# A change to a kernel

A Trainium2 kernel in Tile for eight cores. Each change is traced through the code before it is run; then its result is given, and at the end why.

## The inputs

From the reference program:

~~~python
kernel_name = 'mk_conv_seq_d1_conv_nchw512_be1c3b'
_drawn_inputs = setup_float32
def setup_float32(seed: int = 0):
    np.random.seed(seed)
    _w = jnp.asarray
    def _rec_inputs():
        import jax
        import jax.numpy as jnp
        _gk = jax.random.key(0)
        x = 7.22e-05 + 1 * jax.random.normal(jax.random.fold_in(_gk, 1), (16, 512, 32, 32), jnp.float32)
        return x
    x = _rec_inputs()
    def _L0_conv_setup():
        import jax, jax.numpy as jnp
        import numpy as np
        EPS_W = 0.0001
        EPS_PIX = 1e-08
        B_CONTRIB = 0.3
        def normalize_weight(w, eps=EPS_W):
            O = w.shape[0]
            fan_in = w.size // O
            wf = w.reshape(O, fan_in)
            n = jnp.linalg.norm(wf, axis=1, keepdims=True)
            alpha = np.float32(np.sqrt(1.0 / fan_in, dtype=np.float32))
            return (wf / (eps + alpha * n)).reshape(w.shape)
        def pixnorm(x, eps=EPS_PIX):
            return x / jnp.sqrt(jnp.mean(x * x, axis=-1, keepdims=True) + eps)
        key = jax.random.key(0)
        k1, k2, k3 = jax.random.split(key, 3)
        B, C, H, W = (16, 512, 32, 32)
        x = jax.random.normal(k1, (B, C, H, W), dtype=jnp.float32)
        w_proj = jax.random.normal(k2, (3 * C, C, 1, 1), dtype=jnp.float32)
        w_out = jax.random.normal(k3, (C, C, 1, 1), dtype=jnp.float32)
        return {'x': x, 'w_proj': w_proj, 'w_out': w_out}
    _L0_conv_all = _L0_conv_setup()
    _L0_conv_in = {k: v for k, v in _L0_conv_all.items() if k in ('w_proj', 'w_out', )}
    del _L0_conv_all
    return {
        "x": x,
        "L0_conv_w_proj": _L0_conv_in["w_proj"],
        "L0_conv_w_out": _L0_conv_in["w_out"],
    }
def setup_float32(seed=0):
    import zlib
    import numpy as np
    out = dict(_drawn_inputs(seed))
    spreads = {}
    factors = {}
    for name, (base, spread) in spreads.items():
        noise = np.random.default_rng([zlib.crc32(name.encode()), seed]).standard_normal(out[name].shape)
        drawn = base * np.exp(spread * noise) if base else spread * noise
        out[name] = jnp.asarray(drawn.astype(out[name].dtype))
    for name, factor in factors.items():
        out[name] = (out[name] * factor).astype(out[name].dtype)
    return out
def setup_inputs():
    return {k: jnp.asarray(v).astype(jnp.bfloat16) for k, v in setup_float32(0).items()}
~~~

## The kernel

This version passes the check below.

~~~python
import math
from collections import deque
from concourse import mybir, bass
from concourse.libnrt import PhysicalAddress, get_dma_mask_from_physical, logical_to_physical_core_id
from concourse.masks import make_identity
BF = mybir.dt.bfloat16
F32 = mybir.dt.float32
ACT = mybir.ActivationFunctionType
ALU = mybir.AluOpType
ET = mybir.EngineType
AX = mybir.AxisListType
NB, CT, NP, N = 2, 4, 4, 1024
EPS_W, EPS_PIX, B_C = 1e-4, 1e-8, 0.3
A_C = 1.0 - B_C
DIV = math.sqrt(A_C * A_C + B_C * B_C)
def input_shard_spec():
    return {"x": (("core_a", "core_b", "hbm"), None, None, None)}
def kernel(tc, ins, outs):
    nc = tc.nc
    x, wp, wo, out = ins["x"], ins["L0_conv_w_proj"], ins["L0_conv_w_out"], outs[0]
    PE, V, S, G = nc.tensor, nc.vector, nc.scalar, nc.gpsimd
    xv = x[:, :, :, :].rearrange("b (t p) h w -> b t p (h w)", p=128)
    ov = out[:, :, :, :].rearrange("b (t p) h w -> b t p (h w)", p=128)
    wpv = wp[:, :, :, :].rearrange("(p e t d) c u v -> t e d p (c u v)", p=NP, e=2, t=3, d=64)
    wov = wo[:, :, :, :].rearrange("(t p) c u v -> p t (c u v)", p=128)
    from contextlib import ExitStack
    with ExitStack() as es:
        pool = lambda name, bufs, **k: es.enter_context(tc.tile_pool(name=name, bufs=bufs, **k))
        cp = pool("const", 1)
        dp = pool("dram", 1, space=bass.MemoryType.DRAM)
        wk = pool("work", 2)
        qkp = pool("qk", 3)
        ppool = pool("probs", 2)
        ps_s = pool("ps_s", 3, space=bass.MemoryType.PSUM)
        ps_m = pool("ps_m", 2, space=bass.MemoryType.PSUM)
        land = [[dp.tile([7, CT, 128, 512], BF, name=f"land{b}_{h}") for h in range(2)] for b in range(NB)]
        cc = es.enter_context(tc.collective(
            replica_groups=[list(range(8))],
            shared_outs=[land[b][h][:] for b in range(NB) for h in range(2)], sems=4))
        es.enter_context(tc.manual_schedule(engines={ET.PE}))
        wq = [[cp.tile([128, 512], BF, name=f"w{t}_{p}") for p in range(NP)] for t in range(3)]
        wor = cp.tile([128, CT, 512], BF, name="wor")
        xs = [cp.tile([128, CT, N], BF, name=f"x{b}") for b in range(NB)]
        for t in range(3):
            for e in range(2):
                nc.sync.dma_start(out=wq[t][0][e * 64:e * 64 + 64, :], in_=wpv[t, e][:, 0])
        for c in range(CT):
            nc.scalar.dma_start(out=xs[0][:, c, :], in_=xv[0, c])
        for p in range(1, NP):
            for t in range(3):
                for e in range(2):
                    nc.sync.dma_start(out=wq[t][p][e * 64:e * 64 + 64, :], in_=wpv[t, e][:, p])
        nc.sync.dma_start(out=wor[:], in_=wov)
        for c in range(CT):
            nc.sync.dma_start(out=xs[1][:, c, :], in_=xv[1, c])
        ident = cp.tile([128, 128], BF, name="ident")
        make_identity(nc, ident[:])
        sel = cp.tile([128, 2], BF, name="sel")
        G.memset(sel[:], 0.0)
        G.memset(sel[0:64, 0:1], 1.0 / 64)
        G.memset(sel[64:128, 1:2], 1.0 / 64)
        epsc = cp.tile([128, 1], F32, name="epsc")
        G.memset(epsc[:], EPS_PIX)
        S.preload_act_table_set("natural_log_exp_and_others")
        wnorm = cp.tile([128, 16], F32, name="wnorm")
        wscale = cp.tile([128, 16], F32, name="wscale")
        wT = [[cp.tile([128, CT, 128], BF, name=f"wT{t}_{p}") for p in range(NP)] for t in range(3)]
        woT = [cp.tile([128, CT, 128], BF, name=f"woT{c}") for c in range(CT)]
        def w_norms(srcs, col, mul):
            n = len(srcs)
            for i, s in enumerate(srcs):
                sq = wk.tile([128, 512], BF, name="wsq")
                S.activation(sq[:], s, ACT.Square, accum_out=wnorm[:, col + i:col + i + 1])
            ws_ = wscale[:, col:col + n]
            S.activation(ws_, wnorm[:, col:col + n], ACT.Ln)
            S.activation(ws_, ws_, ACT.Exp, scale=0.5)
            V.tensor_scalar(ws_, ws_, EPS_W * math.sqrt(512.0), 1.0 / mul, op0=ALU.add, op1=ALU.mult)
            V.reciprocal(ws_, ws_)
        def w_transpose(src, col, dst):
            ws = wk.tile([128, 512], BF, name="ws")
            V.tensor_scalar(ws[:], src, wscale[:, col:col + 1], None, op0=ALU.mult)
            pt = ps_m.tile([128, 512], BF, name="pt", tag="mm")
            for c in range(CT):
                PE.transpose(pt[:, c * 128:c * 128 + 128], ws[:, c * 128:c * 128 + 128], ident[:])
            V.tensor_copy(dst[:].rearrange("p a b -> p (a b)"), pt[:])
        qk = {}
        vx = {}
        def proj_half(b, p, t, h):
            def go():
                if h == 0:
                    raw = wk.tile([128, N], BF, name=f"raw{t}")
                    sq = wk.tile([128, N], BF, name=f"sq{t}")
                    nrm = qkp.tile([128, N], BF, name=f"qk{t}")
                    qk[b, p, t] = (raw, sq, nrm)
                raw, sq, nrm = qk[b, p, t]
                pm = ps_m.tile([128, 512], F32, name="pm", tag="mm")
                for c in range(CT):
                    PE.matmul(pm[:], wT[t][p][:, c, :], xs[b][:, c, h * 512:h * 512 + 512],
                              start=c == 0, stop=c == CT - 1)
                sl = slice(h * 512, h * 512 + 512)
                V.tensor_copy(raw[:, sl], pm[:])
                G.tensor_tensor(sq[:, sl], raw[:, sl], raw[:, sl], op=ALU.mult)
            return go
        norms = {}
        def norm_sums(b, p):
            def go():
                pm = ps_m.tile([128, 2, 8, 2], F32, name="pss", tag="mm")
                for t in range(2):
                    sq = qk[b, p, t][1]
                    for i in range(8):
                        PE.matmul(pm[:, t, i, :], sq[:, i * 128:i * 128 + 128], sel[:], start=True, stop=True)
                ms, r = vx[b, p][2], vx[b, p][3]
                V.tensor_copy(ms[:, 0:2], pm[:])
                rl = wk.tile([128, 3, 8, 2], F32, name="lnms")
                S.activation(rl[:], ms[:], ACT.Ln, bias=epsc[:, 0:1])
                S.activation(r[:], rl[:], ACT.Exp, scale=-0.5)
                vr, ve = vx[b, p][:2]
                G.tensor_tensor(ve[:, :, :, 0:64], vr[:].rearrange("p a (e d) -> p a e d", e=2),
                                r[:, 2].unsqueeze(3).to_broadcast([128, 8, 2, 64]), op=ALU.mult)
            return go
        def norm_half(b, p, t, h):
            def go():
                raw, sq, nrm = qk[b, p, t]
                r = vx[b, p][3]
                sl = slice(h * 512, h * 512 + 512)
                pm = ps_m.tile([128, 512], F32, name="pm", tag="mm")
                for i in range(4):
                    for e in range(2):
                        PE.matmul(pm[e * 64:e * 64 + 64, i * 128:i * 128 + 128],
                                  r[:, t, h * 4 + i, e:e + 1].to_broadcast([128, 64]), ident[:],
                                  start=True, stop=True)
                V.tensor_tensor(nrm[:, sl], raw[:, sl], pm[:], op=ALU.mult)
            return go
        def proj_v(b, p, h):
            def go():
                if h == 0:
                    vr = wk.tile([128, 8, 128], BF, name="vr")
                    ve = qkp.tile([128, 8, 2, 65], BF, name="ve")
                    ms = wk.tile([128, 3, 8, 2], F32, name="ms")
                    r = wk.tile([128, 3, 8, 2], BF, name="r")
                    vx[b, p] = (vr, ve, ms, r)
                    G.memset(ve[:, :, :, 64:65], 1.0)
                vr, ve, ms, r = vx[b, p]
                pm = ps_m.tile([128, 512], F32, name="pm", tag="mm")
                for j in range(4):
                    for c in range(CT):
                        tok = (h * 4 + j) * 128
                        PE.matmul(pm[:, j * 128:j * 128 + 128], xs[b][:, c, tok:tok + 128], wT[2][p][:, c, :],
                                  start=c == 0, stop=c == CT - 1)
                vh = vr[:, h * 4:h * 4 + 4, :].rearrange("p a b -> p (a b)")
                V.tensor_copy(vh, pm[:])
                vs = wk.tile([128, 512], BF, name="vs")
                G.tensor_tensor(vs[:], vh, vh, op=ALU.mult)
                V.tensor_reduce(ms[:, 2, h * 4:h * 4 + 4, :], vs[:].rearrange("p (a e d) -> p a e d", d=64, e=2),
                                axis=AX.X, op=ALU.add)
                if h:
                    V.tensor_scalar(ms[:, 2], ms[:, 2], 1.0 / 64, None, op0=ALU.mult)
            return go
        probs = {}
        def window(b, p, j):
            if j == 0:
                probs[b, p] = ppool.tile([128, 8, 2, N], BF, name="P")
            P = probs[b, p]
            q, k = qk[b, p, 0][2], qk[b, p, 1][2]
            tiles = []
            for h in range(2):
                st = ps_s.tile([128, 2, 512], F32, name="st")
                for e in range(2):
                    sl = slice(e * 64, e * 64 + 64)
                    PE.matmul(st[:, e, :], k[sl, j * 128:j * 128 + 128], q[sl, h * 512:h * 512 + 512],
                              start=True, stop=True)
                tiles.append(st)
            for h in range(2):
                S.activation(P[:, j, :, h * 512:h * 512 + 512], tiles[h][:], ACT.Exp, scale=0.125)
        oall = {}
        def av(b, p, e, h):
            def go():
                if (b, p) not in oall:
                    oall[b, p] = wk.tile([128, 8, 128], BF, name="oall")
                P, ve = probs[b, p], vx[b, p][1]
                po = ps_m.tile([128, 4, 65], F32, name="po", tag="mm")
                for i in range(4):
                    for j in range(8):
                        it = (h * 4 + i) * 128
                        PE.matmul(po[:, i, :], P[:, j, e, it:it + 128], ve[:, j, e, :], start=j == 0, stop=j == 7)
                rl = wk.tile([128, 4], F32, name="rl")
                V.reciprocal(rl[:], po[:, :, 64])
                c0 = e * 64
                V.tensor_tensor(oall[b, p][:, h * 4:h * 4 + 4, c0:c0 + 64], po[:, :, 0:64],
                                rl[:].unsqueeze(2).to_broadcast([128, 4, 64]), op=ALU.mult)
            return go
        oT = {}
        def o_transpose(b, p):
            def go():
                oT[b, p] = cp.tile([128, N], BF, name=f"oT{b}_{p}")
                pt = ps_m.tile([128, N], BF, name="pt", tag="mm")
                for i in range(8):
                    PE.transpose(pt[:, i * 128:i * 128 + 128], oall[b, p][:, i, :], ident[:])
                V.tensor_copy(oT[b, p][:], pt[:])
            return go
        ys = {}
        def out_proj(b, h, co):
            def go():
                if co == 0:
                    ys[b, h] = cp.tile([128, CT, 512], BF, name=f"y{b}_{h}")
                pm = ps_m.tile([128, 512], F32, name="pm", tag="mm")
                sl = slice(h * 512, h * 512 + 512)
                for p in range(NP):
                    PE.matmul(pm[:], woT[co][:, p, :], oT[b, p][:, sl], start=p == 0, stop=p == NP - 1)
                V.scalar_tensor_tensor(out=ys[b, h][:, co, :], in0=xs[b][:, co, sl], scalar=A_C / DIV, in1=pm[:],
                                       op0=ALU.mult, op1=ALU.add)
                if co == CT - 1:
                    send(b, h)
            return go
        first = [True]
        def send(b, h):
            y, ld, sem = ys[b, h], land[b][h], cc.sems[b * 2 + h]
            for arm in tc.SwitchCoreId([ET.Pool, ET.SP], n=128):
                r = arm.logical % 8
                if r == 0:
                    if first[0]:
                        cc.wait_entry_barrier(synchronizes=[ld[:]])
                    tot = 0
                    for rr in range(1, 8):
                        ph = logical_to_physical_core_id(arm.logical + rr, 0)
                        tot += get_dma_mask_from_physical(ph, arm.pa.phys).bit_count()
                    cc.wait_inc(sem, tot, acquire=[ld[:]])
                    nc.sync.dma_start(out=ov[b].rearrange("t p f -> p t f")[:, :, h * 512:h * 512 + 512], in_=y[:])
                    for rr in range(1, 8):
                        nc.sync.dma_start(out=ov[2 * rr + b, :, :, h * 512:h * 512 + 512], in_=ld[rr - 1])
                else:
                    pa = PhysicalAddress.from_phys(logical_to_physical_core_id(arm.logical - r, 0))
                    mask = get_dma_mask_from_physical(arm.pa.phys, pa.phys)
                    cc.remote_dma(ld[r - 1].rearrange("t p f -> p t f"), y[:], remote_sem=sem,
                                  pid=pa.pnc, routing_id=pa.rid, dma_engine_mask=mask)
            first[0] = False
        w_norms([wq[t][0][:] for t in range(3)], 0, 1.0)
        for t in range(3):
            w_transpose(wq[t][0][:], t, wT[t][0])
        def qkv(b, p):
            return [proj_half(b, p, 0, 0), proj_half(b, p, 0, 1), proj_half(b, p, 1, 0), proj_half(b, p, 1, 1),
                    proj_v(b, p, 0), proj_v(b, p, 1),
                    norm_sums(b, p), norm_half(b, p, 0, 0), norm_half(b, p, 0, 1), norm_half(b, p, 1, 0), norm_half(b, p, 1, 1)]
        for f in qkv(0, 0):
            f()
        for p in range(1, NP):
            w_norms([wq[t][p][:] for t in range(3)], 3 * p, 1.0)
        w_norms([wor[:, c, :] for c in range(CT)], 12, B_C / DIV)
        pairs = [(b, p) for b in range(NB) for p in range(NP)]
        for n, (b, p) in enumerate(pairs):
            fill = []
            if n + 1 < len(pairs):
                nb_, np_ = pairs[n + 1]
                if nb_ == 0:
                    fill += [lambda t=t: w_transpose(wq[t][np_][:], 3 * np_ + t, wT[t][np_]) for t in range(3)]
                q_ = qkv(nb_, np_)
            else:
                q_ = []
            if n:
                pb, pp = pairs[n - 1]
                a_ = [av(pb, pp, e, h) for e in range(2) for h in range(2)] + [o_transpose(pb, pp)]
            else:
                a_ = []
            while q_ or a_:
                if q_:
                    fill.append(q_.pop(0))
                if a_:
                    fill.append(a_.pop(0))
            if n == 3:
                fill += [lambda c=c: w_transpose(wor[:, c, :], 12 + c, woT[c]) for c in range(CT)]
            if n in (5, 6):
                fill += [out_proj(0, n - 5, co) for co in range(CT)]
            per = len(fill) / 8.0
            done = 0
            for j in range(8):
                window(b, p, j)
                while done < min(len(fill), round(per * (j + 1))):
                    fill[done]()
                    done += 1
        b, p = pairs[-1]
        for e in range(2):
            for h in range(2):
                av(b, p, e, h)()
        o_transpose(b, p)()
        for h in range(2):
            for co in range(CT):
                out_proj(b, h, co)()
~~~

## The check

Each version is built for the chip and then run in the instruction-level simulator with its race detector on. The run must end, and the outputs must be finite and agree with the reference within bounds. A version can fail by a data race, a semaphore race, a deadlock, NaN or inf, wrong values, a read of memory that it has not written, or a refusal by the build. The simulator fills memory that was never written with NaN and refuses most reads of bytes that still belong to an earlier tile. Tile gives a tile its slot at its first write; tiles of one tag take their slots in the order in which the code first writes them, while other ready work may be reordered; a deadlock over slots is found when the kernel is built.

## Change 1, to the kernel above

~~~diff
--- before.py
+++ after.py
@@ -10,6 +10,7 @@
 ET = mybir.EngineType
 AX = mybir.AxisListType
 NB, CT, NP, N = 2, 4, 4, 1024
+WIN = 2
 EPS_W, EPS_PIX, B_C = 1e-4, 1e-8, 0.3
 A_C = 1.0 - B_C
 DIV = math.sqrt(A_C * A_C + B_C * B_C)
@@ -21,7 +22,7 @@
     PE, V, S, G = nc.tensor, nc.vector, nc.scalar, nc.gpsimd
     xv = x[:, :, :, :].rearrange("b (t p) h w -> b t p (h w)", p=128)
     ov = out[:, :, :, :].rearrange("b (t p) h w -> b t p (h w)", p=128)
-    wpv = wp[:, :, :, :].rearrange("(p e t d) c u v -> t e d p (c u v)", p=NP, e=2, t=3, d=64)
+    wpv = wp[:, :, :, :].rearrange("(p e t d) c u v -> e d p t (c u v)", p=NP, e=2, t=3, d=64)
     wov = wo[:, :, :, :].rearrange("(t p) c u v -> p t (c u v)", p=128)
     from contextlib import ExitStack
     with ExitStack() as es:
@@ -29,8 +30,8 @@
         cp = pool("const", 1)
         dp = pool("dram", 1, space=bass.MemoryType.DRAM)
         wk = pool("work", 2)
-        qkp = pool("qk", 3)
-        ppool = pool("probs", 2)
+        qkp = pool("qk", 4)
+        ppool = pool("probs", 3)
         ps_s = pool("ps_s", 3, space=bass.MemoryType.PSUM)
         ps_m = pool("ps_m", 2, space=bass.MemoryType.PSUM)
         land = [[dp.tile([7, CT, 128, 512], BF, name=f"land{b}_{h}") for h in range(2)] for b in range(NB)]
@@ -38,33 +39,26 @@
             replica_groups=[list(range(8))],
             shared_outs=[land[b][h][:] for b in range(NB) for h in range(2)], sems=4))
         es.enter_context(tc.manual_schedule(engines={ET.PE}))
-        wq = [[cp.tile([128, 512], BF, name=f"w{t}_{p}") for p in range(NP)] for t in range(3)]
+        wr = cp.tile([128, NP, 3, 512], BF, name="wr")
         wor = cp.tile([128, CT, 512], BF, name="wor")
         xs = [cp.tile([128, CT, N], BF, name=f"x{b}") for b in range(NB)]
-        for t in range(3):
+        for e, q in ((0, nc.sync), (1, nc.scalar)):
+            q.dma_start(out=wr[e * 64:e * 64 + 64, 0], in_=wpv[e][:, 0])
+        for c in range(0, CT, 2):
+            nc.sync.dma_start(out=xs[0][:, c:c + 2, :], in_=xv[0].rearrange("t p f -> p t f")[:, c:c + 2])
+        for p in range(1, NP):
             for e in range(2):
-                nc.sync.dma_start(out=wq[t][0][e * 64:e * 64 + 64, :], in_=wpv[t, e][:, 0])
-        for c in range(CT):
-            nc.scalar.dma_start(out=xs[0][:, c, :], in_=xv[0, c])
-        for p in range(1, NP):
-            for t in range(3):
-                for e in range(2):
-                    nc.sync.dma_start(out=wq[t][p][e * 64:e * 64 + 64, :], in_=wpv[t, e][:, p])
+                nc.sync.dma_start(out=wr[e * 64:e * 64 + 64, p], in_=wpv[e][:, p])
         nc.sync.dma_start(out=wor[:], in_=wov)
-        for c in range(CT):
-            nc.sync.dma_start(out=xs[1][:, c, :], in_=xv[1, c])
+        nc.sync.dma_start(out=xs[1][:], in_=xv[1].rearrange("t p f -> p t f"))
         ident = cp.tile([128, 128], BF, name="ident")
         make_identity(nc, ident[:])
-        sel = cp.tile([128, 2], BF, name="sel")
-        G.memset(sel[:], 0.0)
-        G.memset(sel[0:64, 0:1], 1.0 / 64)
-        G.memset(sel[64:128, 1:2], 1.0 / 64)
         epsc = cp.tile([128, 1], F32, name="epsc")
         G.memset(epsc[:], EPS_PIX)
         S.preload_act_table_set("natural_log_exp_and_others")
         wnorm = cp.tile([128, 16], F32, name="wnorm")
         wscale = cp.tile([128, 16], F32, name="wscale")
-        wT = [[cp.tile([128, CT, 128], BF, name=f"wT{t}_{p}") for p in range(NP)] for t in range(3)]
+        wT = [cp.tile([128, CT, 384], BF, name=f"wT{p}") for p in range(NP)]
         woT = [cp.tile([128, CT, 128], BF, name=f"woT{c}") for c in range(CT)]
         def w_norms(srcs, col, mul):
             n = len(srcs)
@@ -79,139 +73,95 @@
         def w_transpose(src, col, dst):
             ws = wk.tile([128, 512], BF, name="ws")
             V.tensor_scalar(ws[:], src, wscale[:, col:col + 1], None, op0=ALU.mult)
+            pt = ps_m.tile([128, CT, 128], BF, name="pt", tag="mm")
+            for c in range(CT):
+                PE.transpose(pt[:, c, :], ws[:, c * 128:c * 128 + 128], ident[:])
+            V.tensor_copy(dst, pt[:])
+        qkv = {}
+        def qkv_proj(b, p, g):
+            if g == 0:
+                raw = wk.tile([128, 8, 384], BF, name="raw")
+                ve = qkp.tile([128, 8, 2, 65], BF, name="ve")
+                qkT = qkp.tile([128, 2, N], BF, name="qkT")
+                ms = wk.tile([128, 8, 6], F32, name="ms")
+                r = wk.tile([128, 8, 6], BF, name="r")
+                qkn = wk.tile([128, 8, 256], BF, name="qkn")
+                qkv[b, p] = dict(raw=raw, ve=ve, qkT=qkT, ms=ms, r=r, qkn=qkn)
+                G.memset(ve[:, :, :, 64:65], 1.0)
+            d = qkv[b, p]
+            raw, ms, r = d["raw"], d["ms"], d["r"]
+            for t in (2 * g, 2 * g + 1):
+                pm = ps_m.tile([128, 384], F32, name="pm", tag="mm")
+                for c in range(CT):
+                    PE.matmul(pm[:], xs[b][:, c, t * 128:t * 128 + 128], wT[p][:, c, :], start=c == 0, stop=c == CT - 1)
+                V.tensor_copy(raw[:, t, :], pm[:])
+            two = raw[:, 2 * g:2 * g + 2, :]
+            sq = wk.tile([128, 2, 384], BF, name="sq")
+            G.tensor_tensor(sq[:], two, two, op=ALU.mult)
+            V.tensor_reduce(ms[:, 2 * g:2 * g + 2, :], sq[:].rearrange("p t (s d) -> p t s d", d=64), axis=AX.X, op=ALU.add)
+            if g % 2:
+                hs = slice(2 * g - 2, 2 * g + 2)
+                ln = wk.tile([128, 4, 6], F32, name="ln")
+                S.activation(ln[:], ms[:, hs, :], ACT.Ln, bias=epsc[:, 0:1], scale=1.0 / 64)
+                S.activation(r[:, hs, :], ln[:], ACT.Exp, scale=-0.5)
+                rw = raw[:, hs, :].rearrange("p t (s d) -> p t s d", d=64)
+                G.tensor_tensor(d["qkn"][:, hs, :].rearrange("p t (s d) -> p t s d", d=64), rw[:, :, 0:4, :],
+                                r[:, hs, 0:4].unsqueeze(3).to_broadcast([128, 4, 4, 64]), op=ALU.mult)
+                G.tensor_tensor(d["ve"][:, hs, :, 0:64], rw[:, :, 4:6, :],
+                                r[:, hs, 4:6].unsqueeze(3).to_broadcast([128, 4, 2, 64]), op=ALU.mult)
+        def qkv_transpose(b, p, h):
+            d = qkv[b, p]
+            pt = ps_m.tile([128, 2, 512], BF, name="pt", tag="mm")
+            for s_ in range(2):
+                for i in range(4):
+                    PE.transpose(pt[:, s_, i * 128:i * 128 + 128], d["qkn"][:, h * 4 + i, s_ * 128:s_ * 128 + 128], ident[:])
+            V.tensor_copy(d["qkT"][:, :, h * 512:h * 512 + 512], pt[:])
+        probs = {}
+        def scores(u, j):
+            b, p, h = u
+            if j == 0:
+                probs[u] = ppool.tile([128, 8, 2, 512], BF, name="P")
+            qkT = qkv[b, p]["qkT"]
+            st = ps_s.tile([128, 2, 512], F32, name="st")
+            for e in range(2):
+                sl = slice(e * 64, e * 64 + 64)
+                PE.matmul(st[:, e, :], qkT[sl, 1, j * 128:j * 128 + 128], qkT[sl, 0, h * 512:h * 512 + 512],
+                          start=True, stop=True)
+            return st
+        def exps(u, j, st):
+            S.activation(probs[u][:, j], st[:], ACT.Exp, scale=0.125)
+        oall, oT, ys = {}, {}, {}
+        def av(u, e):
+            b, p, h = u
+            if e == 0:
+                oall[u] = wk.tile([128, 4, 128], BF, name="oall")
+            P, ve = probs[u], qkv[b, p]["ve"]
+            po = ps_m.tile([128, 4, 65], F32, name="po", tag="mm")
+            for i in range(4):
+                for j in range(8):
+                    PE.matmul(po[:, i, :], P[:, j, e, i * 128:i * 128 + 128], ve[:, j, e, :], start=j == 0, stop=j == 7)
+            rl = wk.tile([128, 4], F32, name="rl")
+            V.reciprocal(rl[:], po[:, :, 64])
+            V.tensor_tensor(oall[u][:, :, e * 64:e * 64 + 64], po[:, :, 0:64],
+                            rl[:].unsqueeze(2).to_broadcast([128, 4, 64]), op=ALU.mult)
+        def o_transpose(u):
+            b, p, h = u
+            oT[u] = cp.tile([128, 512], BF, name=f"oT{b}_{p}_{h}")
             pt = ps_m.tile([128, 512], BF, name="pt", tag="mm")
-            for c in range(CT):
-                PE.transpose(pt[:, c * 128:c * 128 + 128], ws[:, c * 128:c * 128 + 128], ident[:])
-            V.tensor_copy(dst[:].rearrange("p a b -> p (a b)"), pt[:])
-        qk = {}
-        vx = {}
-        def proj_half(b, p, t, h):
-            def go():
-                if h == 0:
-                    raw = wk.tile([128, N], BF, name=f"raw{t}")
-                    sq = wk.tile([128, N], BF, name=f"sq{t}")
-                    nrm = qkp.tile([128, N], BF, name=f"qk{t}")
-                    qk[b, p, t] = (raw, sq, nrm)
-                raw, sq, nrm = qk[b, p, t]
-                pm = ps_m.tile([128, 512], F32, name="pm", tag="mm")
-                for c in range(CT):
-                    PE.matmul(pm[:], wT[t][p][:, c, :], xs[b][:, c, h * 512:h * 512 + 512],
-                              start=c == 0, stop=c == CT - 1)
-                sl = slice(h * 512, h * 512 + 512)
-                V.tensor_copy(raw[:, sl], pm[:])
-                G.tensor_tensor(sq[:, sl], raw[:, sl], raw[:, sl], op=ALU.mult)
-            return go
-        norms = {}
-        def norm_sums(b, p):
-            def go():
-                pm = ps_m.tile([128, 2, 8, 2], F32, name="pss", tag="mm")
-                for t in range(2):
-                    sq = qk[b, p, t][1]
-                    for i in range(8):
-                        PE.matmul(pm[:, t, i, :], sq[:, i * 128:i * 128 + 128], sel[:], start=True, stop=True)
-                ms, r = vx[b, p][2], vx[b, p][3]
-                V.tensor_copy(ms[:, 0:2], pm[:])
-                rl = wk.tile([128, 3, 8, 2], F32, name="lnms")
-                S.activation(rl[:], ms[:], ACT.Ln, bias=epsc[:, 0:1])
-                S.activation(r[:], rl[:], ACT.Exp, scale=-0.5)
-                vr, ve = vx[b, p][:2]
-                G.tensor_tensor(ve[:, :, :, 0:64], vr[:].rearrange("p a (e d) -> p a e d", e=2),
-                                r[:, 2].unsqueeze(3).to_broadcast([128, 8, 2, 64]), op=ALU.mult)
-            return go
-        def norm_half(b, p, t, h):
-            def go():
-                raw, sq, nrm = qk[b, p, t]
-                r = vx[b, p][3]
-                sl = slice(h * 512, h * 512 + 512)
-                pm = ps_m.tile([128, 512], F32, name="pm", tag="mm")
-                for i in range(4):
-                    for e in range(2):
-                        PE.matmul(pm[e * 64:e * 64 + 64, i * 128:i * 128 + 128],
-                                  r[:, t, h * 4 + i, e:e + 1].to_broadcast([128, 64]), ident[:],
-                                  start=True, stop=True)
-                V.tensor_tensor(nrm[:, sl], raw[:, sl], pm[:], op=ALU.mult)
-            return go
-        def proj_v(b, p, h):
-            def go():
-                if h == 0:
-                    vr = wk.tile([128, 8, 128], BF, name="vr")
-                    ve = qkp.tile([128, 8, 2, 65], BF, name="ve")
-                    ms = wk.tile([128, 3, 8, 2], F32, name="ms")
-                    r = wk.tile([128, 3, 8, 2], BF, name="r")
-                    vx[b, p] = (vr, ve, ms, r)
-                    G.memset(ve[:, :, :, 64:65], 1.0)
-                vr, ve, ms, r = vx[b, p]
-                pm = ps_m.tile([128, 512], F32, name="pm", tag="mm")
-                for j in range(4):
-                    for c in range(CT):
-                        tok = (h * 4 + j) * 128
-                        PE.matmul(pm[:, j * 128:j * 128 + 128], xs[b][:, c, tok:tok + 128], wT[2][p][:, c, :],
-                                  start=c == 0, stop=c == CT - 1)
-                vh = vr[:, h * 4:h * 4 + 4, :].rearrange("p a b -> p (a b)")
-                V.tensor_copy(vh, pm[:])
-                vs = wk.tile([128, 512], BF, name="vs")
-                G.tensor_tensor(vs[:], vh, vh, op=ALU.mult)
-                V.tensor_reduce(ms[:, 2, h * 4:h * 4 + 4, :], vs[:].rearrange("p (a e d) -> p a e d", d=64, e=2),
-                                axis=AX.X, op=ALU.add)
-                if h:
-                    V.tensor_scalar(ms[:, 2], ms[:, 2], 1.0 / 64, None, op0=ALU.mult)
-            return go
-        probs = {}
-        def window(b, p, j):
-            if j == 0:
-                probs[b, p] = ppool.tile([128, 8, 2, N], BF, name="P")
-            P = probs[b, p]
-            q, k = qk[b, p, 0][2], qk[b, p, 1][2]
-            tiles = []
-            for h in range(2):
-                st = ps_s.tile([128, 2, 512], F32, name="st")
-                for e in range(2):
-                    sl = slice(e * 64, e * 64 + 64)
-                    PE.matmul(st[:, e, :], k[sl, j * 128:j * 128 + 128], q[sl, h * 512:h * 512 + 512],
-                              start=True, stop=True)
-                tiles.append(st)
-            for h in range(2):
-                S.activation(P[:, j, :, h * 512:h * 512 + 512], tiles[h][:], ACT.Exp, scale=0.125)
-        oall = {}
-        def av(b, p, e, h):
-            def go():
-                if (b, p) not in oall:
-                    oall[b, p] = wk.tile([128, 8, 128], BF, name="oall")
-                P, ve = probs[b, p], vx[b, p][1]
-                po = ps_m.tile([128, 4, 65], F32, name="po", tag="mm")
-                for i in range(4):
-                    for j in range(8):
-                        it = (h * 4 + i) * 128
-                        PE.matmul(po[:, i, :], P[:, j, e, it:it + 128], ve[:, j, e, :], start=j == 0, stop=j == 7)
-                rl = wk.tile([128, 4], F32, name="rl")
-                V.reciprocal(rl[:], po[:, :, 64])
-                c0 = e * 64
-                V.tensor_tensor(oall[b, p][:, h * 4:h * 4 + 4, c0:c0 + 64], po[:, :, 0:64],
-                                rl[:].unsqueeze(2).to_broadcast([128, 4, 64]), op=ALU.mult)
-            return go
-        oT = {}
-        def o_transpose(b, p):
-            def go():
-                oT[b, p] = cp.tile([128, N], BF, name=f"oT{b}_{p}")
-                pt = ps_m.tile([128, N], BF, name="pt", tag="mm")
-                for i in range(8):
-                    PE.transpose(pt[:, i * 128:i * 128 + 128], oall[b, p][:, i, :], ident[:])
-                V.tensor_copy(oT[b, p][:], pt[:])
-            return go
-        ys = {}
+            for i in range(4):
+                PE.transpose(pt[:, i * 128:i * 128 + 128], oall[u][:, i, :], ident[:])
+            V.tensor_copy(oT[u][:], pt[:])
         def out_proj(b, h, co):
-            def go():
-                if co == 0:
-                    ys[b, h] = cp.tile([128, CT, 512], BF, name=f"y{b}_{h}")
-                pm = ps_m.tile([128, 512], F32, name="pm", tag="mm")
-                sl = slice(h * 512, h * 512 + 512)
-                for p in range(NP):
-                    PE.matmul(pm[:], woT[co][:, p, :], oT[b, p][:, sl], start=p == 0, stop=p == NP - 1)
-                V.scalar_tensor_tensor(out=ys[b, h][:, co, :], in0=xs[b][:, co, sl], scalar=A_C / DIV, in1=pm[:],
-                                       op0=ALU.mult, op1=ALU.add)
-                if co == CT - 1:
-                    send(b, h)
-            return go
+            if co == 0:
+                ys[b, h] = cp.tile([128, CT, 512], BF, name=f"y{b}_{h}")
+            pm = ps_m.tile([128, 512], F32, name="pm", tag="mm")
+            sl = slice(h * 512, h * 512 + 512)
+            for p in range(NP):
+                PE.matmul(pm[:], woT[co][:, p, :], oT[b, p, h][:], start=p == 0, stop=p == NP - 1)
+            V.scalar_tensor_tensor(out=ys[b, h][:, co, :], in0=xs[b][:, co, sl], scalar=A_C / DIV, in1=pm[:],
+                                   op0=ALU.mult, op1=ALU.add)
+            if co == CT - 1:
+                send(b, h)
         first = [True]
         def send(b, h):
             y, ld, sem = ys[b, h], land[b][h], cc.sems[b * 2 + h]
@@ -234,54 +184,78 @@
                     cc.remote_dma(ld[r - 1].rearrange("t p f -> p t f"), y[:], remote_sem=sem,
                                   pid=pa.pnc, routing_id=pa.rid, dma_engine_mask=mask)
             first[0] = False
-        w_norms([wq[t][0][:] for t in range(3)], 0, 1.0)
-        for t in range(3):
-            w_transpose(wq[t][0][:], t, wT[t][0])
-        def qkv(b, p):
-            return [proj_half(b, p, 0, 0), proj_half(b, p, 0, 1), proj_half(b, p, 1, 0), proj_half(b, p, 1, 1),
-                    proj_v(b, p, 0), proj_v(b, p, 1),
-                    norm_sums(b, p), norm_half(b, p, 0, 0), norm_half(b, p, 0, 1), norm_half(b, p, 1, 0), norm_half(b, p, 1, 1)]
-        for f in qkv(0, 0):
-            f()
-        for p in range(1, NP):
-            w_norms([wq[t][p][:] for t in range(3)], 3 * p, 1.0)
-        w_norms([wor[:, c, :] for c in range(CT)], 12, B_C / DIV)
-        pairs = [(b, p) for b in range(NB) for p in range(NP)]
-        for n, (b, p) in enumerate(pairs):
-            fill = []
-            if n + 1 < len(pairs):
-                nb_, np_ = pairs[n + 1]
-                if nb_ == 0:
-                    fill += [lambda t=t: w_transpose(wq[t][np_][:], 3 * np_ + t, wT[t][np_]) for t in range(3)]
-                q_ = qkv(nb_, np_)
+        units = [(0, p, h) for p in range(NP) for h in range(2)] + [(1, p, h) for h in range(2) for p in range(NP)]
+        done = {}
+        work = []
+        def add(urg, cost, lag, needs, name, emit):
+            work.append((urg, len(work), cost, lag, needs, name, emit))
+        first_use = {}
+        for n, (b, p, h) in enumerate(units):
+            first_use.setdefault((b, p), n)
+        for (b, p), n in first_use.items():
+            if b == 0:
+                for t in range(3):
+                    add(n - 2.0, 300, 900, [], ("w", p, t),
+                        lambda p=p, t=t: w_transpose(wr[:, p, t, :], 3 * p + t, wT[p][:, :, t * 128:t * 128 + 128]))
+            for g in range(4):
+                add(n - 1.5, 1600, 7500, [("w", p, t) for t in range(3)], ("A", b, p, g),
+                    lambda b=b, p=p, g=g: qkv_proj(b, p, g))
+            for h in range(2):
+                add(n - 0.8, 530, 1200, [("A", b, p, 2 * h), ("A", b, p, 2 * h + 1)], ("T", b, p, h),
+                    lambda b=b, p=p, h=h: qkv_transpose(b, p, h))
+        for c in range(CT):
+            add(7.2, 300, 900, [], ("wo", c), lambda c=c: w_transpose(wor[:, c, :], 12 + c, woT[c][:]))
+        for n, u in enumerate(units):
+            b, p, h = u
+            for e in range(2):
+                add(n + 1, 1070, 1200, [("P", u)], ("AV", u, e), lambda u=u, e=e: av(u, e))
+            add(n + 1.3, 270, 900, [("AV", u, 0), ("AV", u, 1)], ("OT", u), lambda u=u: o_transpose(u))
+        for b in range(NB):
+            for h in range(2):
+                last = max(n for n, u in enumerate(units) if u[0] == b and u[2] == h)
+                for co in range(CT):
+                    add(last + 2.5, 1050, 900, [("OT", (b, p, h)) for p in range(NP)] + [("wo", co)], ("Y", b, h, co),
+                        lambda b=b, h=h, co=co: out_proj(b, h, co))
+        work.sort(key=lambda w: w[:2])
+        t, act, free = 0.0, 0.0, [0.0] * 3
+        tiles = deque((u, j) for u in units for j in range(8))
+        while work or tiles:
+            ready = lambda need: all(done.get(x, 1e18) <= t for x in need)
+            if tiles:
+                u, j = tiles[0]
+                b, p, h = u
+                k = units.index(u)
+                need = [("T", b, p, 0), ("T", b, p, 1)] if j == 0 else []
+                if j == 0 and k >= 3:
+                    need += [("AV", units[k - 3], e) for e in range(2)]
+                free.sort()
+                n = min(WIN, 8 - j)
+                if ready(need) and free[n - 1] <= t + 108:
+                    t += 108
+                    sts = []
+                    for i in range(n):
+                        tiles.popleft()
+                        sts.append(scores(u, j + i))
+                        t += 263
+                        act = max(act, t + 350) + 904
+                        free[i] = act + 250
+                    for i in range(n):
+                        exps(u, j + i, sts[i])
+                    t += 108
+                    if j + n == 8:
+                        done["P", u] = act + 300
+                    continue
+            for i, w in enumerate(work):
+                if ready(w[4]):
+                    break
             else:
-                q_ = []
-            if n:
-                pb, pp = pairs[n - 1]
-                a_ = [av(pb, pp, e, h) for e in range(2) for h in range(2)] + [o_transpose(pb, pp)]
-            else:
-                a_ = []
-            while q_ or a_:
-                if q_:
-                    fill.append(q_.pop(0))
-                if a_:
-                    fill.append(a_.pop(0))
-            if n == 3:
-                fill += [lambda c=c: w_transpose(wor[:, c, :], 12 + c, woT[c]) for c in range(CT)]
-            if n in (5, 6):
-                fill += [out_proj(0, n - 5, co) for co in range(CT)]
-            per = len(fill) / 8.0
-            done = 0
-            for j in range(8):
-                window(b, p, j)
-                while done < min(len(fill), round(per * (j + 1))):
-                    fill[done]()
-                    done += 1
-        b, p = pairs[-1]
-        for e in range(2):
-            for h in range(2):
-                av(b, p, e, h)()
-        o_transpose(b, p)()
-        for h in range(2):
-            for co in range(CT):
-                out_proj(b, h, co)()
+                t += 100
+                continue
+            work.pop(i)
+            if w[5][0] == "w" and w[5][2] == 0:
+                w_norms([wr[:, w[5][1], t_, :] for t_ in range(3)], 3 * w[5][1], 1.0)
+            if w[5] == ("wo", 0):
+                w_norms([wor[:, c, :] for c in range(CT)], 12, B_C / DIV)
+            w[6]()
+            t += w[2]
+            done[w[5]] = t + w[3]
~~~

### Trace

1. Hunks in order.
   - `WIN = 2` is new.
   - `wpv` is regrouped to `e d p t (c u v)`.
   - `qkp` goes from 3 to 4 bufs and `ppool` from 2 to 3.
   - One tile `wr` [128,4,3,512] replaces twelve `wq` tiles, with loads on the sync and scalar queues.
   - `xs` loads are merged. `sel` is removed. `wT` becomes one [128,CT,384] tile per p.
   - `w_transpose` takes an AP as `dst`.
   - `qkv_proj`, `qkv_transpose`, `scores`, `exps`, `av`, `o_transpose` and `out_proj` replace the old closures. The tags include raw, ve, qkT, ms, r, qkn, sq, ln, P, oall, rl, st and mm.
   - A host-side list scheduler replaces the fixed fill loop. `send` is untouched.

2. Do the loads match in shape and cover every byte? `wpv[e][:, 0]` has dims d, t, c = [64,3,512], and `wr[e*64:e*64+64, 0]` is [64,3,512]. Both e and p=0..3 are covered. For x, `[:, c:c+2]` with c=0 and 2 gives [128,2,1024] twice. Row (p,e,t,d) lands at partition e*64+d of `wr[:,p,t]`, the same layout as the old `wq[t][p]`. The loads close.

3. Are the weights normalised before use? `w_norms` runs when `w[5][2] == 0`, which is t=0 of each p. The three w items of one p share an urgency and sort by index, so t=0 is first. Columns 3p..3p+2 match `3 * p + t`. For wo, `("wo", 0)` triggers columns 12..15. The tuple fields agree: w[2] cost, w[3] lag, w[4] needs, w[5] name, w[6] emit. Nothing reads `wscale` early.

4. Projection values. The moving operand `wT[p][:, c, :]` is [128,384], with q at 0..127, k at 128..255 and v at 256..383. Each tile t holds 128 tokens on partitions. The PSUM output is 1536 B, inside one bank. Segments s of 64 are q0 q1 k0 k1 v0 v1. `rw[:, :, 0:4, :]` goes to qkn and `4:6` to ve. `scale=1.0 / 64` inside Ln makes the mean and eps is the bias, so r = (mean+eps)^-0.5. At g=1 `hs` is 0..4, and at g=3 it is 4..8; `ms` rows 0..3 come from g=0,1 and rows 4..7 from g=2,3. No row is read unwritten, and the reduce writes fp32.

5. Operands. GpSimd reads only raw, sq, r, qkn and ve, all in SBUF; PSUM is drained by `V.tensor_copy`. The Trainium skill's PSUM page forbids GpSimd there, and no new line breaks it. The broadcast `[128,4,4,64]` keeps three free dims. A 2-byte transpose writes slots in pairs as aligned words; here runs are 128 long from even offsets, so each pair is aligned. `pt` [128,2,512] bf16 is 2048 B, one bank.

6. Scores. `qkT[sl,1,...]` is k and `qkT[sl,0,...]` is q, matching `s_` = 0, 1 over qkn columns 0 and 128. e=0 and e=1 use different row halves but write `st[:, 0]` and `st[:, 1]`, each 2 KiB, so separate banks. PSUM: 3×2 + 2 = 8 banks. Two st are written before their exps and three slots exist, so the first score of each window needs only exps already emitted. Keys of all tokens need both T halves, and `need` lists both at j=0.

7. AV and output. P is [key, j, e, query], `ve` column 64 is set by memset, and `po[:, 0..3, :]` groups run one after another, each with start on its first matmul. Clearing bits in the bank leaves finished groups' data intact. `oT` is per half and `out_proj` reads all four p of `oT[b,p,h]`, gated by all four OT and `wo`.

8. Could the list scheduler emit PE work in an order that starves a slot? Run it.
   - w for p=0 ends at t=900 and is done at 1800; w for p=1 fills up to 1800.
   - A(0,0,0..3) ends at 3400, 5000, 6600 and 8200, done 7500 later.
   - A(0,1,0..2) ends at 13000. T(0,0,0) is ready from 12500 and is emitted. A(0,1,3) ends at 15130, two w items of p=2 follow, and T(0,0,1) is emitted at 15730.
   - The remaining w runs to 17460, when T is done and the first window goes out; t=18202.
   - A(0,2,0) is emitted next, A(0,2,1) after T(0,1,0).

9. qkn has two slots and the third is first written in A(0,2,1): both T(0,0) are already emitted. In general it is enough that T(k) precedes A(k+2,g=1). Even with no windows, A(k+1) takes 6400 and A(k+2,0) brings it to 8000 past A(k,3), more than the 7500 lag, and T sorts earlier. So this holds at every pair. raw's third slot needs only GpSimd reads emitted with A(k).

10. ve and qkT have four slots. Pair (1,0) reuses pair (0,0), whose last readers are AV of unit 1 and scores of unit 1. Continuing: unit 0's P is done at 28375, AV(0) is emitted from 28630, and unit 1's P is done near 37483 just after A(0,3,1). AV(1) follows at 38268 with urgency 2, ahead of A(0,3,2) at 4.5 and A(1,0) at 6.5. So the fifth ve comes after AV(1). A middle case: A(1,1) reuses pair 1 and falls around unit 5, with AV(3) emitted in unit 4. The last, A(1,3), comes in about units 8–9, after AV(7) becomes ready at the end of unit 7. The sum here is approximate, but even an early memset would only hold ve, not the mm tiles, which V drains into raw.

11. P has three slots: `k >= 3` demands AV of unit k-3, both e. oall has two: after AV(k), AV(k+1) costs 2140, over the 1200 lag, so OT(k) precedes AV(k+2). mm tiles are drained by V copies whose inputs precede them.

12. Does the host loop end? If nothing is ready, `t += 100`; every need names an added item, and P names are set at j+n==8. Closures bind by defaults, and `ready` reads the current t. `deque` is already imported.

13. Sends. Urgencies 8.5, 9.5, 13.5 and 17.5 with co in index order keep (0,0),(0,1),(1,0),(1,1). `wo` items finish in order, so co=3 is last and y is complete. Semaphore counts and `land` buffers are untouched.

14. Space: const about 82 KB, work about 31 KB, qk about 25 KB, P 49152 B, roughly 187 KB against about 208 KiB. It fits with margin.

15. Weighing: no fault found. The riskiest new access is the qkn/ve slot reuse under the list order, closed by the 7500 lag against five 1600 costs and by the sort on urgency; P is closed by `need += [("AV", units[k - 3], e)...]`. The forecast is a pass, with remaining doubt over build-time slot cycles.

Verdict before the run: it passes the check (chance of passing: 85 in 100).

### Result

The version passed the check.

## Why change 1 passed

A near version read memory that it had not written, or went out of bounds:

~~~text
concourse.bass_interp.WorkerFailure: Worker process crashed during simulation: 1 (exit code 1), 2 (exit code 1), 3 (exit code 1), 4 (exit code 1), 5 (exit code 1), 6 (exit code 1), 7 (exit code 1), 8 (exit code 1)
Worker 1 raised RuntimeError: Attempt to read data for sbuf tensor wscale_148 (id: 13) accessed memory that's uninitialized
(The other workers' errors are in this exception's `raised`, and on stderr.)
~~~

From that version to this one:

~~~diff
--- before.py
+++ after.py
@@ -218,8 +218,6 @@
                         lambda b=b, h=h, co=co: out_proj(b, h, co))
         work.sort(key=lambda w: w[:2])
-        w_norms([wr[:, 0, t, :] for t in range(3)], 0, 1.0)
         t, act, free = 0.0, 0.0, [0.0] * 3
         tiles = deque((u, j) for u in units for j in range(8))
-        normed = 0
         while work or tiles:
             ready = lambda need: all(done.get(x, 1e18) <= t for x in need)
@@ -255,11 +253,9 @@
                 continue
             work.pop(i)
+            if w[5][0] == "w" and w[5][2] == 0:
+                w_norms([wr[:, w[5][1], t_, :] for t_ in range(3)], 3 * w[5][1], 1.0)
+            if w[5] == ("wo", 0):
+                w_norms([wor[:, c, :] for c in range(CT)], 12, B_C / DIV)
             w[6]()
             t += w[2]
             done[w[5]] = t + w[3]
-            if w[5][0] == "A" and w[5][3] == 0 and normed < 4:
-                normed += 1
-                if normed < NP:
-                    w_norms([wr[:, normed, t_, :] for t_ in range(3)], 3 * normed, 1.0)
-                else:
-                    w_norms([wor[:, c, :] for c in range(CT)], 12, B_C / DIV)
~~~

The order in which the host loop emits work could most easily have broken `wscale`: `w_transpose` reads `wscale[:, col:col + 1]`, and Tile can only make it depend on a write that the code has already traced. In this version the write comes directly before: `if w[5][0] == "w" and w[5][2] == 0:` calls `w_norms` ahead of `w[6]()`. The three w items of one p have equal urgency and empty needs, so the sort by index puts t=0 first. The `("wo", 0)` test does the same for columns 12 to 15.

The near version computed columns 0 to 2 up front and called the next `w_norms` only after an A item with g=0. But the p=0 transposes are emitted by t=900 and are done at 1200, 1500 and 1800, so no A item is ready until 1800. The loop therefore emits the p=1 transposes at 900, 1200 and 1500, before A(0,0,0) triggers columns 3 to 5. The message names `wscale` as uninitialized. It gives no column; column 3 is the likely one, since the code traces its read first, in the p=1 transpose with t=0.

The deciding rule, from the code and the message: the columns of an SBUF tile that an instruction such as this `V.tensor_scalar` reads must be written, in code order, before that read.

On a chip. No chip run of this version is shown, and a pass in the simulator leaves that open.

The trace in hindsight. The forecast was right. Step 3 decided it, closing the `wscale` order by the sort and the `w[5][2] == 0` test; step 8's p=1 transposes before t=1800 are the near version's failing case.

Step 10 is false in "P is done near 37483 just after A(0,3,1)": by the loop's own costs A(0,3,1) ends at 37526, 43 later than 37483. AV(1) at 38268 still stands. Step 10 also rests on a guess, "would only hold ve", and its admitted approximation for the last pair, "about units 8–9", is early: by the same costs A(1,3,0) is emitted at 112320, after unit 9's last window and before unit 10's first, so it still follows AV(7). Step 5 is wrong that GpSimd reads sq, qkn and ve: it reads raw and r and writes those three; all are in SBUF, so its conclusion stands. The pass settles the open doubt over slot cycles at build. The other recounted times and space sums agree.

To carry over. When a fixed emission order is replaced by a host-side list scheduler, run its first picks by hand and check that each helper that writes a shared tile is called before the first item that reads its columns, rather than tied to another item's turn.
